# A change to a kernel

A Trainium2 kernel in Tile. Each change is traced through the code before it is run; then its result is given, and at the end why.

## The inputs

The reference program's inputs, by name, type and shape:

~~~text
L0_attn_x: float32 [16, 512, 256]
L0_attn_ln1_g: float32 [256]
L0_attn_ln1_b: float32 [256]
L0_attn_ln2_g: float32 [256]
L0_attn_ln2_b: float32 [256]
L0_attn_W_qkv: float32 [256, 768]
L0_attn_W_O: float32 [256, 256]
L0_attn_b_O: float32 [256]
L0_attn_W_ug: float32 [256, 384]
L0_attn_b_ug: float32 [384]
L0_attn_B_w: float32 [256, 128]
L0_attn_A: float32 [128]
L0_attn_C_w: float32 [128, 256]
L0_attn_mlp_W1: float32 [256, 1024]
L0_attn_mlp_b1: float32 [1024]
L0_attn_mlp_W2: float32 [1024, 256]
L0_attn_mlp_b2: float32 [256]
L0_ffn_gate_w: float32 [256, 8]
L0_ffn_dense_1_w: float32 [8, 1024, 256]
L0_ffn_dense_1_b: float32 [8, 1024]
L0_ffn_dense_2_w: float32 [8, 256, 512]
L0_ffn_dense_2_b: float32 [8, 256]
L0_c: float32 [16, 256]
L0_wmod: float32 [256, 1536]
~~~

## The kernel

This version passes the check below. Parts that the changes do not touch are left out, as marked.

~~~python
from contextlib import ExitStack
import concourse.bass as bass
import concourse.tile as tile
from concourse import mybir
from concourse._compat import with_exitstack
from concourse.masks import make_identity
F32 = mybir.dt.float32
I32 = mybir.dt.int32
AF = mybir.ActivationFunctionType
ALU = mybir.AluOpType
AX = mybir.AxisListType
PSUM = bass.MemoryType.PSUM
DRAM = bass.MemoryType.DRAM
P = 128
D = 256
KC = D // P
HEADS = 16
DH = D // HEADS
WIN = 64
S_DIM = 128
SEQ = 512
NT = SEQ // P
NWIN = SEQ // WIN
MLP = 4 * D
NE = 8
FF = 512
FC = FF // P
LIMIT = 9.0
ALPHA = 1.702
EPS = 1e-5
NEG = -1.0e30
TS = 256
TS_LOG = 8
TOKENS = 16 * SEQ
NTOK = TOKENS // P
CAP = TS + TOKENS
NTILE = (2 * TOKENS + NE * (TS - 1)) // TS
NROW = NE * CAP + (NE + 1) * TS
@with_exitstack
def block_kernel(
    ctx: ExitStack,
    tc: tile.TileContext,
# ... lines 43 to 62 left out
):
    nc = tc.nc
    NB = x.shape[0]
    const = ctx.enter_context(tc.tile_pool(name="const", bufs=1))
    dram = ctx.enter_context(tc.tile_pool(name="dram", bufs=1, space=DRAM))
    ident = const.tile([P, P], F32, name="ident")
    make_identity(nc, ident)
    eps = const.tile([P, 1], F32, name="eps")
    nc.vector.memset(eps, EPS)
    mod_d = dram.tile([NB, 6, D], F32, name="mod_d")
    h_d = dram.tile([TOKENS, 2 * D], F32, name="h_d")
    place_d = dram.tile([NROW, 2], F32, name="place_d")
    out_rows = out.rearrange("b s d -> (b s) d")
    w = ctx.enter_context(tc.tile_pool(name="w", bufs=1))
    wexp = ctx.enter_context(tc.tile_pool(name="wexp", bufs=2))
    with tc.tile_pool(name="zero", bufs=1) as zp:
        zero = zp.tile([P, NE * CAP * 2 // P], F32, name="zero")
        nc.vector.memset(zero, 0.0)
        nc.sync.dma_start(
            out=place_d[: NE * CAP, :].rearrange("(p r) c -> p (r c)", p=P), in_=zero
        )
        idle = zp.tile([P, NE + 1, 2, 2], F32, name="idle")
# ... lines 85 to 92 left out
    ones = w.tile([P, P], F32, name="ones")
    nc.vector.memset(ones, 1.0)
    one8 = w.tile([P, NE], F32, name="one8")
    nc.vector.memset(one8, 1.0)
    lower = w.tile([P, P], F32, name="lower")
# ... lines 98 to 102 left out
    tok0 = w.tile([P, NTOK], F32, name="tok0")
# ... lines 104 to 107 left out
    jcol = w.tile([P, NTILE], F32, name="jcol")
# ... lines 109 to 112 left out
    rev = w.tile([P, NT, NE], F32, name="rev")
    first_place = w.tile([P, NT, NE], F32, name="first_place")
# ... lines 115 to 117 left out
    seen = w.tile([P, NE], F32, name="seen")
    nc.gpsimd.memset(seen, 0.0)
    gate_sb = w.tile([P, KC, NE], F32, name="gate_sb")
    nc.sync.dma_start(out=gate_sb, in_=gate_w)
    eb2 = w.tile([NE, D], F32, name="eb2")
    nc.sync.dma_start(out=eb2, in_=e_b2)
    with tc.tile_pool(name="mod", bufs=1) as mp, tc.tile_pool(
        name="mod_ps", bufs=1, space=PSUM
    ) as mps:
        cT_sb = mp.tile([P, KC, NB], F32, name="cT_sb")
        nc.sync.dma_start(out=cT_sb, in_=cT)
        wm = mp.tile([P, KC, 6 * D], F32, name="wm")
        nc.sync.dma_start(out=wm, in_=wmod)
        sg = mp.tile([P, KC, NB], F32, name="sg")
        nc.scalar.activation(sg, cT_sb, AF.Sigmoid)
        sc = mp.tile([P, KC, NB], F32, name="sc")
        nc.vector.tensor_mul(sc, cT_sb, sg)
        mod = mp.tile([NB, 6, D], F32, name="mod")
        for i in range(3):
            pm = mps.tile([NB, 2, D], F32, tag="pm", bufs=2, name=f"pm{i}")
# ... lines 138 to 146 left out
        m6 = mp.tile([NB, 6, D], F32, name="m6")
        for dst, src in ((0, 0), (3, 3)):
            nc.vector.tensor_copy(m6[:, dst, :], mod[:, src, :])
            nc.vector.tensor_scalar_add(m6[:, dst + 1, :], mod[:, src + 1, :], 1.0)
        for src in (2, 5):
            mag = mp.tile([NB, D], F32, tag="mag", bufs=2, name=f"mag{src}")
            nc.scalar.activation(mag, mod[:, src, :], AF.Abs)
            nc.vector.tensor_scalar_max(mag, mag, 0.25)
            sgn = mp.tile([NB, D], F32, tag="sgn", bufs=2, name=f"sgn{src}")
# ... lines 156 to 159 left out
    def mean_rstd(pool, src, tag):
        st = pool.tile([P, NT, nc.vector.BN_STATS_DIM], F32, tag="st", name=f"st_{tag}")
        mv = pool.tile([P, NT, nc.vector.BN_AGGR_DIM], F32, tag="mv", name=f"mv_{tag}")
        for t in range(NT):
            nc.vector.bn_stats(st[:, t, :], src[:, t, :])
            nc.vector.bn_aggr(mv[:, t, :], st[:, t, :])
        rs = pool.tile([P, NT], F32, tag="rs", name=f"rs_{tag}")
        nc.scalar.activation(rs, mv[:, :, 1], AF.Sqrt, bias=eps)
        nc.vector.reciprocal(rs, rs)
        return mv, rs
    def normalize(dst, src, mv, rs):
        for t in range(NT):
            nc.vector.tensor_scalar(
                dst[:, t, :], src[:, t, :], mv[:, t, 0:1], rs[:, t : t + 1], ALU.subtract, ALU.mult
            )
    with ExitStack() as p1:
        w1p = p1.enter_context(tc.tile_pool(name="w1", bufs=1))
        sb = p1.enter_context(tc.tile_pool(name="sb1", bufs=2))
        small = p1.enter_context(tc.tile_pool(name="small1", bufs=3))
        ps = p1.enter_context(tc.tile_pool(name="ps1", bufs=2, space=PSUM))
        def load(ap, name):
            t = w1p.tile(list(ap.shape), F32, name=name)
            nc.sync.dma_start(out=t, in_=ap)
            return t
# ... lines 184 to 190 left out
        b1_sb = load(b1, "b1_sb")
        mw1_sb = load(mw1, "mw1_sb")
        mw2_sb = load(mw2, "mw2_sb")
        row_sb = w1p.tile([P, 3, D], F32, name="row_sb")
        nc.sync.dma_start(out=row_sb, in_=rows.partition_broadcast(P))
        wcn_sb = w1p.tile([P, D], F32, name="wcn_sb")
        nc.scalar.mul(wcn_sb, wc_sb, -1.0)
        wd_sb = w1p.tile([P, KC, S_DIM], F32, name="wd_sb")
        nc.vector.tensor_add(wd_sb, wub_sb[:, 0], wub_sb[:, 1])
        a_bc = w1p.tile([P, SEQ], F32, name="a_bc")
        nc.vector.tensor_copy(a_bc, a_sb.to_broadcast([P, SEQ]))
        mask = w1p.tile([P, 2 * WIN], F32, name="mask")
        nc.gpsimd.memset(mask, 0.0)
        for half in range(2):
# ... lines 205 to 213 left out
        mask0 = w1p.tile([P, 2 * WIN], F32, name="mask0")
        nc.gpsimd.tensor_copy(mask0, mask)
        nc.gpsimd.memset(mask0[0:WIN, 0:WIN], NEG)
        blk = w1p.tile([P, P // DH], F32, name="blk")
# ... lines 218 to 226 left out
        par = w1p.tile([P, 2], F32, name="par")
# ... lines 228 to 230 left out
        def to_features(src, dst, scale_i, off, b):
            for k in range(KC):
                pt = ps.tile([P, SEQ], F32, tag="mm", name=f"pt_{scale_i}_{b}_{k}")
                for t in range(NT):
                    nc.tensor.transpose(
                        pt[:, t * P : (t + 1) * P], src[:, t, k * P : (k + 1) * P], ident
                    )
                nc.scalar.activation(
                    dst[:, k, off : off + SEQ],
                    pt,
                    AF.Identity,
                    bias=cols_sb[:, scale_i + 1, k : k + 1],
                    scale=cols_sb[:, scale_i, k : k + 1],
                )
        def front(b):
            t = {}
            t["x"] = x_sb = sb.tile([P, NT, D], F32, tag="x", name=f"x_{b}")
            nc.sync.dma_start(out=x_sb, in_=x[b].rearrange("(t p) d -> p t d", p=P))
            t["rows"] = mr = sb.tile([P, 6, D], F32, tag="mr", name=f"mr_{b}")
            nc.sync.dma_start(out=mr, in_=mod_d[b].partition_broadcast(P))
            t["h"] = h = sb.tile([P, NT, D], F32, tag="h", name=f"h_{b}")
            normalize(h, x_sb, *mean_rstd(small, x_sb, f"a{b}"))
            nc.gpsimd.tensor_mul(h, h, mr[:, 1, :].unsqueeze(1).to_broadcast([P, NT, D]))
            nc.gpsimd.tensor_add(h, h, mr[:, 0, :].unsqueeze(1).to_broadcast([P, NT, D]))
            xn = sb.tile([P, NT, D], F32, tag="xn", bufs=1, name=f"xn_{b}")
            normalize(xn, h, *mean_rstd(small, h, f"b{b}"))
            t["xnT"] = xnT = sb.tile([P, KC, WIN + SEQ], F32, tag="xnT", bufs=1, name=f"xnT_{b}")
            nc.gpsimd.memset(xnT[:, :, 0:WIN], 0.0)
            to_features(xn, xnT, 0, WIN, b)
            t["q"] = q = sb.tile([P, 2, KC, SEQ], F32, tag="q", bufs=1, name=f"q_{b}")
            t["k"] = kT = sb.tile([P, KC, WIN + SEQ], F32, tag="k", name=f"k_{b}")
            nc.gpsimd.memset(kT[:, :, 0:WIN], 0.0)
            for c in range(2 * KC):
                pq = ps.tile([P, SEQ], F32, tag="mm", name=f"pq_{b}_{c}")
                for k in range(KC):
                    nc.tensor.matmul(
                        pq, wqkv_sb[:, k, c * P : (c + 1) * P], xnT[:, k, WIN:],
                        start=(k == 0), stop=(k == KC - 1),
                    )
                if c < KC:
                    nc.vector.tensor_scalar_mul(q[:, 0, c, :], pq, par[:, 0:1])
                    nc.scalar.activation(q[:, 1, c, :], pq, AF.Identity, scale=par[:, 1:2])
                else:
                    nc.scalar.copy(kT[:, c - KC, WIN:], pq)
            t["v"] = v = sb.tile([P, NWIN, D], F32, tag="v", bufs=1, name=f"v_{b}")
            for n in range(0, NWIN, 2):
                pv = ps.tile([P, 2, D], F32, tag="mm", name=f"pv_{b}_{n}")
                for i in range(2):
                    for k in range(KC):
                        nc.tensor.matmul(
                            pv[:, i, :],
                            xnT[:, k, (n + i) * WIN : (n + i + 2) * WIN],
                            wqkv_sb[:, k, 2 * D : 3 * D],
                            start=(k == 0), stop=(k == KC - 1),
                        )
                if n % 4:
                    nc.vector.tensor_copy(v[:, n : n + 2, :], pv)
                else:
                    nc.scalar.copy(v[:, n : n + 2, :], pv)
            pd = ps.tile([P, SEQ], F32, tag="mm", name=f"pd_{b}")
            for k in range(KC):
                nc.tensor.matmul(
                    pd, wd_sb[:, k, :], xnT[:, k, WIN:], start=(k == 0), stop=(k == KC - 1)
                )
            dr = sb.tile([P, SEQ], F32, tag="dr", bufs=1, name=f"dr_{b}")
            nc.scalar.activation(dr, pd, AF.Identity, bias=cols_sb[:, 4, 0:1])
            t["s"] = s = sb.tile([P, SEQ], F32, tag="s", name=f"s_{b}")
            nc.vector.tensor_tensor_scan(s, a_bc, dr, 0.0, ALU.mult, ALU.add)
            t["g"] = g = sb.tile([P, NT, D], F32, tag="g", name=f"g_{b}")
            for tt in range(0, NT, 2):
                pg = ps.tile([P, 2, D], F32, tag="mm", name=f"pg_{b}_{tt}")
                for i in range(2):
                    for k in range(KC):
                        nc.tensor.matmul(
                            pg[:, i, :],
                            xnT[:, k, WIN + (tt + i) * P : WIN + (tt + i + 1) * P],
# ... lines 307 to 309 left out
                nc.vector.tensor_add(
                    g[:, tt : tt + 2, :], pg, row_sb[:, 0, :].unsqueeze(1).to_broadcast([P, 2, D])
                )
            nc.scalar.activation(g, g, AF.Sigmoid)
            return t
        def scores(b, t, qt, j):
            q, kT = t["q"], t["k"]
            rs = slice(32 * j, 32 * j + 32)
            sc = ps.tile([P, 4, 2 * WIN], F32, tag="sc", name=f"sc_{b}_{qt}_{j}")
            for c in range(KC):
                for e in range(2):
                    for half in range(2):
                        n = 2 * qt + half
                        nc.tensor.matmul(
                            sc[half * WIN : (half + 1) * WIN, 2 * c + e, :],
                            q[rs, e, c, n * WIN : (n + 1) * WIN],
                            kT[rs, c, n * WIN : (n + 2) * WIN],
                            start=True, stop=True,
                        )
            sm = sb.tile([P, 4, 2 * WIN], F32, tag="sm", bufs=3, name=f"sm_{b}_{qt}_{j}")
            mk = mask0 if qt == 0 else mask
            nc.vector.tensor_add(sm, sc, mk.unsqueeze(1).to_broadcast([P, 4, 2 * WIN]))
            nm = small.tile([P, 4], F32, tag="nm", name=f"nm_{b}_{qt}_{j}")
            nc.vector.tensor_reduce(out=nm, in_=sm, axis=AX.X, op=ALU.max, negate=True)
            return sm, nm
        def attend(b, t, qt, j, sm, nm, sums, po):
            for i in range(4):
                hd = (i // 2) * (HEADS // KC) + 2 * j + i % 2
                nc.scalar.activation(
                    sm[:, i, :], sm[:, i, :], AF.Exp, bias=nm[:, i : i + 1],
                    accum_out=sums[:, hd : hd + 1],
                )
            pp = ps.tile([P, 4, P], F32, tag="pp", name=f"pp_{b}_{qt}_{j}")
            for i in range(4):
                nc.tensor.transpose(pp[:, i, :], sm[:, i, :], ident)
            pT = sb.tile([P, 4, P], F32, tag="pT", bufs=3, name=f"pT_{b}_{qt}_{j}")
            if j % 2:
                nc.scalar.copy(pT, pp)
            else:
                nc.vector.tensor_copy(pT, pp)
            for i in range(4):
                hd = (i // 2) * (HEADS // KC) + 2 * j + i % 2
                for half in range(2):
                    nc.tensor.matmul(
                        po[half * WIN : (half + 1) * WIN, hd * DH : (hd + 1) * DH],
                        pT[:, i, half * WIN : (half + 1) * WIN],
                        t["v"][:, 2 * qt + half, hd * DH : (hd + 1) * DH],
                        start=True, stop=True,
                    )
        def attention(b, t):
            x2 = t["x2"] = sb.tile([P, NT, D], F32, tag="x2", name=f"x2_{b}")
            units = [(qt, j) for qt in range(NT) for j in range(4)]
            ahead = {0: scores(b, t, *units[0])}
            for u, (qt, j) in enumerate(units):
                if u + 1 < len(units):
                    ahead[u + 1] = scores(b, t, *units[u + 1])
                if j == 0:
                    sums = small.tile([P, HEADS], F32, tag="sums", name=f"sums_{b}_{qt}")
                    po = ps.tile([P, D], F32, tag="po", bufs=1, name=f"po_{b}_{qt}")
                attend(b, t, qt, j, *ahead.pop(u), sums, po)
                if j == 3:
                    mix(b, t, qt, sums, po, x2)
        def mix(b, t, qt, sums, po, x2):
            nc.vector.reciprocal(sums, sums)
            o = sb.tile([P, D], F32, tag="o", name=f"o_{b}_{qt}")
            nc.vector.tensor_mul(
                o.rearrange("p (h e) -> p h e", e=DH),
                po.rearrange("p (h e) -> p h e", e=DH),
                sums.unsqueeze(2).to_broadcast([P, HEADS, DH]),
            )
            pt = ps.tile([P, KC, P], F32, tag="pp", name=f"pot_{b}_{qt}")
            for c in range(KC):
                nc.tensor.transpose(pt[:, c, :], o[:, c * P : (c + 1) * P], ident)
            oT = sb.tile([P, KC, P], F32, tag="oT", name=f"oT_{b}_{qt}")
            nc.scalar.copy(oT, pt)
            pa = ps.tile([P, 2, D], F32, tag="pa", bufs=1, name=f"pa_{b}_{qt}")
            st = t["s"][:, qt * P : (qt + 1) * P]
            for c in range(KC):
                nc.tensor.matmul(pa[:, 0, :], oT[:, c, :], wo_sb[:, c, :], start=(c == 0), stop=False)
            nc.tensor.matmul(pa[:, 0, :], st, wcn_sb, start=False, stop=True)
            nc.tensor.matmul(pa[:, 1, :], st, wc_sb, start=True, stop=True)
            d = sb.tile([P, D], F32, tag="d", name=f"d_{b}_{qt}")
            nc.vector.tensor_add(d, pa[:, 0, :], row_sb[:, 1, :])
            nc.vector.tensor_mul(d, d, t["g"][:, qt, :])
            nc.vector.tensor_add(d, d, pa[:, 1, :])
            nc.gpsimd.tensor_add(x2[:, qt, :], d, t["h"][:, qt, :])
        def back(b, t):
            x2, mr = t["x2"], t["rows"]
            xn = sb.tile([P, NT, D], F32, tag="xn", bufs=1, name=f"xn2_{b}")
            normalize(xn, x2, *mean_rstd(small, x2, f"c{b}"))
            hT = sb.tile([P, KC, SEQ], F32, tag="hT", bufs=1, name=f"hT_{b}")
            to_features(xn, hT, 2, 0, b)
            nc.gpsimd.tensor_add(x2, x2, row_sb[:, 2, :].unsqueeze(1).to_broadcast([P, NT, D]))
            m = sb.tile([P, MLP // P, SEQ], F32, tag="m", bufs=1, name=f"m_{b}")
            for f in range(MLP // P):
                pm = ps.tile([P, SEQ], F32, tag="mm", name=f"pmlp_{b}_{f}")
                for k in range(KC):
                    nc.tensor.matmul(
                        pm, mw1_sb[:, k, f * P : (f + 1) * P], hT[:, k, :],
                        start=(k == 0), stop=(k == KC - 1),
                    )
                nc.scalar.activation(m[:, f, :], pm, AF.Gelu, bias=b1_sb[:, f : f + 1])
            for tt in range(0, NT, 2):
                py = ps.tile([P, 2, D], F32, tag="mm", name=f"py_{b}_{tt}")
                for i in range(2):
                    for f in range(MLP // P):
                        nc.tensor.matmul(
                            py[:, i, :],
                            m[:, f, (tt + i) * P : (tt + i + 1) * P],
                            mw2_sb[:, f, :],
                            start=(f == 0), stop=(f == MLP // P - 1),
                        )
                nc.vector.tensor_add(x2[:, tt : tt + 2, :], py, x2[:, tt : tt + 2, :])
            nc.gpsimd.tensor_mul(x2, x2, mr[:, 2, :].unsqueeze(1).to_broadcast([P, NT, D]))
            nc.gpsimd.tensor_add(x2, x2, t["x"])
        def one_hot(lg, tag):
            mx = small.tile([P, NT], F32, tag="mx", name=f"mx_{tag}")
            nc.vector.tensor_reduce(out=mx, in_=lg, axis=AX.X, op=ALU.max)
            oh = small.tile([P, NT, NE], F32, tag="oh", name=f"oh_{tag}")
            nc.vector.tensor_tensor(oh, lg, mx.unsqueeze(2).to_broadcast([P, NT, NE]), ALU.is_equal)
            nc.vector.tensor_mul(oh, oh, rev)
            first = small.tile([P, NT], F32, tag="first", name=f"first_{tag}")
            nc.vector.tensor_reduce(out=first, in_=oh, axis=AX.X, op=ALU.max)
            nc.vector.tensor_tensor(oh, oh, first.unsqueeze(2).to_broadcast([P, NT, NE]), ALU.is_equal)
            return mx, oh
        def others(pl, both, pr):
            far = float(NROW)
            nr = small.tile([P, NT, NE], F32, tag="nr", bufs=1, name="nr")
            nc.vector.tensor_sub(nr, tok0[:, :NT].unsqueeze(2).to_broadcast([P, NT, NE]), pr)
            over = small.tile([P, NT, NE], F32, tag="over", bufs=1, name="over")
# ... lines 440 to 443 left out
            ni = small.tile([P, NT, NE], I32, tag="ni", bufs=1, name="ni")
            nc.vector.tensor_scalar_add(ni, nr, -float(TS))
            none = small.tile([P, NT, 2], F32, tag="none", bufs=1, name="none")
            nc.gpsimd.memset(none, 0.0)
            nc.gpsimd.tensor_copy(none[:, :, 0], tok0[:, :NT])
            for e in range(NE):
                for i in range(NT):
                    nc.gpsimd.indirect_dma_start(
                        out=place_d,
                        out_offset=bass.IndirectOffsetOnAxis(ap=ni[:, i, e : e + 1], axis=0),
                        in_=none[:, i, :], in_offset=None,
                        bounds_check=NROW - 1, oob_is_err=False,
                    )
        def route(b, t):
            x2, mr = t["x2"], t["rows"]
            hn = sb.tile([P, NT, D], F32, tag="xn", bufs=1, name=f"hn_{b}")
            normalize(hn, x2, *mean_rstd(small, x2, f"d{b}"))
            nc.gpsimd.tensor_mul(hn, hn, mr[:, 4, :].unsqueeze(1).to_broadcast([P, NT, D]))
            nc.gpsimd.tensor_add(hn, hn, mr[:, 3, :].unsqueeze(1).to_broadcast([P, NT, D]))
            mine = h_d[b * SEQ : (b + 1) * SEQ, :].rearrange("(t p) d -> p t d", p=P)
            nc.sync.dma_start(out=mine[:, :, :D], in_=hn)
            nc.sync.dma_start(
                out=mine[:, :, D:], in_=mr[:, 5, :].unsqueeze(1).to_broadcast([P, NT, D])
            )
            hT = sb.tile([P, KC, SEQ], F32, tag="hT", bufs=1, name=f"hTg_{b}")
            for k in range(KC):
                pt = ps.tile([P, SEQ], F32, tag="mm", name=f"ptg_{b}_{k}")
                for i in range(NT):
                    nc.tensor.transpose(
                        pt[:, i * P : (i + 1) * P], hn[:, i, k * P : (k + 1) * P], ident
                    )
                nc.scalar.copy(hT[:, k, :], pt)
            pg = ps.tile([P, NT, NE], F32, tag="mm", name=f"pgate_{b}")
            for i in range(NT):
                for k in range(KC):
                    nc.tensor.matmul(
                        pg[:, i, :], hT[:, k, i * P : (i + 1) * P], gate_sb[:, k, :],
                        start=(k == 0), stop=(k == KC - 1),
                    )
            lg = small.tile([P, NT, NE], F32, tag="lg", name=f"lg_{b}")
            nc.vector.tensor_copy(lg, pg)
            m1, oh1 = one_hot(lg, f"{b}_0")
            rest = small.tile([P, NT, NE], F32, tag="rest", name=f"rest_{b}")
            nc.vector.scalar_tensor_tensor(rest, oh1, NEG, lg, ALU.mult, ALU.add)
            m2, oh2 = one_hot(rest, f"{b}_1")
            pl = small.tile([P, 2, NT, 2], F32, tag="pl", name=f"pl_{b}")
            r1, r2 = pl[:, 0, :, 1], pl[:, 1, :, 1]
            dl = small.tile([P, NT], F32, tag="dl", name=f"dl_{b}")
            nc.vector.tensor_sub(dl, m2, m1)
            nc.scalar.activation(dl, dl, AF.Exp)
            den = small.tile([P, NT], F32, tag="den", name=f"den_{b}")
# ... lines 495 to 499 left out
            both = small.tile([P, NT, NE], F32, tag="both", name=f"both_{b}")
            nc.vector.tensor_add(both, oh1, oh2)
            ahead = small.tile([P, NT, NE], F32, tag="ahead", name=f"ahead_{b}")
            nc.gpsimd.tensor_copy(ahead[:, 0, :], seen)
            for i in range(1, NT):
                nc.gpsimd.tensor_add(ahead[:, i, :], ahead[:, i - 1, :], both[:, i - 1, :])
            nc.gpsimd.tensor_add(seen, ahead[:, NT - 1, :], both[:, NT - 1, :])
            pr = ps.tile([P, NT, NE], F32, tag="mm", name=f"prank_{b}")
            nc.tensor.matmul(pr, lower, both, start=True, stop=False)
            nc.tensor.matmul(pr, ones, ahead, start=False, stop=True)
            at = small.tile([P, NT, NE], F32, tag="at", name=f"at_{b}")
            nc.vector.tensor_add(at, pr, first_place)
            slot = small.tile([P, 2, NT], I32, tag="slot", name=f"slot_{b}")
            for c, oh in ((0, oh1), (1, oh2)):
                pick = small.tile([P, NT, NE], F32, tag="pick", name=f"pick_{b}_{c}")
                nc.vector.tensor_mul(pick, at, oh)
                sf = small.tile([P, NT], F32, tag="sf", name=f"sf_{b}_{c}")
# ... lines 517 to 527 left out
            wt = small.tile([P, NT, NE], F32, tag="wt", name=f"wt_{b}")
            nc.vector.tensor_mul(wt, oh1, r1.unsqueeze(2).to_broadcast([P, NT, NE]))
            nc.vector.tensor_mul(oh2, oh2, r2.unsqueeze(2).to_broadcast([P, NT, NE]))
            nc.vector.tensor_add(wt, wt, oh2)
            pw = ps.tile([NE, NT, P], F32, tag="mm", name=f"pw_{b}")
            for i in range(NT):
                nc.tensor.transpose(pw[:, i, :], wt[:, i, :], ident)
            wT = sb.tile([NE, NT, P], F32, tag="wT", bufs=1, name=f"wT_{b}")
            nc.vector.tensor_copy(wT, pw)
            for tt in range(0, NT, 2):
                pb = ps.tile([P, 2, D], F32, tag="mm", name=f"pb_{b}_{tt}")
                for i in range(2):
                    nc.tensor.matmul(pb[:, i, :], wT[:, tt + i, :], eb2, start=True, stop=True)
                bias = sb.tile([P, 2, D], F32, tag="bias", bufs=1, name=f"bias_{b}_{tt}")
                nc.vector.tensor_mul(bias, pb, mr[:, 5, :].unsqueeze(1).to_broadcast([P, 2, D]))
                nc.gpsimd.tensor_add(x2[:, tt : tt + 2, :], x2[:, tt : tt + 2, :], bias)
            nc.sync.dma_start(out=out[b].rearrange("(t p) d -> p t d", p=P), in_=x2)
        cur = front(0)
        for b in range(NB):
            attention(b, cur)
            nxt = front(b + 1) if b + 1 < NB else None
            back(b, cur)
            route(b, cur)
            cur = nxt
    with ExitStack() as p2:
        sb = p2.enter_context(tc.tile_pool(name="sb2", bufs=2))
        ps = p2.enter_context(tc.tile_pool(name="ps2", bufs=1, space=PSUM))
        pc = ps.tile([P, NE], F32, tag="aux", bufs=2, name="pc")
        nc.tensor.matmul(pc, ones, seen, start=True, stop=True)
        cnt = w.tile([P, NE], I32, name="cnt")
        nc.vector.tensor_scalar_add(cnt, pc, float(TS - 1))
        nc.vector.tensor_single_scalar(cnt, cnt, TS_LOG, ALU.arith_shift_right)
        nt = w.tile([P, NE], F32, name="nt")
        nc.vector.tensor_copy(nt, cnt)
        upto = w.tile([P, NE], F32, name="upto")
        nc.vector.tensor_tensor_scan(upto, one8, nt, 0.0, ALU.mult, ALU.add)
        past = w.tile([P, NTILE, NE], F32, name="past")
        nc.vector.tensor_tensor(
            past,
            upto.unsqueeze(1).to_broadcast([P, NTILE, NE]),
            jcol.unsqueeze(2).to_broadcast([P, NTILE, NE]),
            ALU.is_le,
        )
        ej = w.tile([P, NTILE], F32, name="ej")
        nc.vector.tensor_reduce(out=ej, in_=past, axis=AX.X, op=ALU.add)
        eji = w.tile([P, NTILE], I32, name="eji")
        nc.vector.tensor_scalar_min(eji, ej, float(NE - 1))
        adv = w.tile([P, NE], F32, name="adv")
        nc.vector.tensor_scalar(adv, nt, -float(TS), float(CAP), ALU.mult, ALU.add)
        hop = w.tile([P, NTILE, NE], F32, name="hop")
        nc.vector.tensor_mul(hop, past, adv.unsqueeze(1).to_broadcast([P, NTILE, NE]))
        rowj = w.tile([P, NTILE], F32, name="rowj")
        nc.vector.tensor_reduce(out=rowj, in_=hop, axis=AX.X, op=ALU.add)
        rowi = w.tile([P, NTILE], I32, name="rowi")
        nc.vector.scalar_tensor_tensor(rowi, jcol, float(TS), rowj, ALU.mult, ALU.add)
        last_load = []
        def register(cell, top):
            with ExitStack() as order:
                if last_load:
                    order.enter_context(tc.issue_after(last_load[0].ins))
                return nc.sync.value_load(cell, min_val=0, max_val=top)
        def weights(j):
            e = register(eji[0:1, j : j + 1], NE - 1)
            w1 = wexp.tile([P, KC, 2, FF], F32, tag="w1", name=f"we1_{j}")
# ... lines 592 to 594 left out
            b1 = sb.tile([P, 2, FC], F32, tag="b1", bufs=3, name=f"be1_{j}")
# ... lines 596 to 598 left out
            w2 = wexp.tile([P, FC, D], F32, tag="w2", name=f"we2_{j}")
# ... lines 600 to 606 left out
        def gather(j):
            r = register(rowi[0:1, j : j + 1], NROW - 2 * TS)
            mt = sb.tile([P, 2, 2, 2], F32, tag="mt", bufs=4, name=f"mt_{j}")
# ... lines 610 to 616 left out
            gi = sb.tile([P, 2], I32, tag="gi", bufs=4, name=f"gi_{j}")
            nc.gpsimd.tensor_copy(gi, mt[:, :, 0])
            rows = []
            for h in range(2):
                hr = sb.tile([P, 2 * D], F32, tag=f"hr{h}", bufs=5, name=f"hr_{j}_{h}")
# ... lines 622 to 626 left out
            real = sb.tile([P, 2], F32, tag="real", bufs=4, name=f"real_{j}")
            nc.gpsimd.tensor_single_scalar(real, mt[:, :, 1], 0.0, ALU.is_gt)
            so = sb.tile([P, 2], F32, tag="so", bufs=4, name=f"so_{j}")
            nc.gpsimd.tensor_sub(so, mt[:, :, 0], before[:, :, 0])
            nc.gpsimd.tensor_mul(so, so, real)
            si = sb.tile([P, 2], I32, tag="si", bufs=4, name=f"si_{j}")
# ... lines 633 to 635 left out
        def hidden(j, w1, b1, rows):
            pt = ps.tile([P, KC, TS], F32, tag="aux", bufs=2, name=f"ptt_{j}")
# ... lines 638 to 642 left out
            hT = sb.tile([P, KC, TS], F32, tag="hT2", name=f"hT2_{j}")
            nc.scalar.copy(hT, pt)
            act = sb.tile([P, FC, TS], F32, tag="act", name=f"act_{j}")
            for ff in range(0, FC, 2):
                g = sb.tile([P, 2, TS], F32, tag="g2", name=f"g2_{j}_{ff}")
                v = sb.tile([P, 2, TS], F32, tag="v2", name=f"v2_{j}_{ff}")
                for s, dst in ((0, g), (1, v)):
                    pgv = ps.tile([P, 2, TS], F32, tag="pgv", bufs=4, name=f"pgv_{j}_{ff}_{s}")
# ... lines 651 to 663 left out
                sg = sb.tile([P, 2, TS], F32, tag="sg2", name=f"sg2_{j}_{ff}")
# ... lines 665 to 670 left out
        def combine(j, act, mt, w2, si, rows):
            py = ps.tile([P, 2, D], F32, tag="py", bufs=2, name=f"pye_{j}")
# ... lines 673 to 679 left out
            for h in range(2):
                y = sb.tile([P, D], F32, tag=f"y{h}", name=f"y_{j}_{h}")
# ... lines 682 to 691 left out
                for prev in last_adds:
                    tc.add_manual_dep(adds[h].ins, prev.ins.name, landed)
# ... lines 694 to 698 left out
        nxt = weights(0)
        tokens[1] = gather(1)
        late = None
        for j in range(NTILE):
# ... lines 703 to 708 left out
            if late is not None:
                late()
            def late(j=j, act=act, mt=mt, w2=w2, si=si, rows=rows):
                combine(j, act, mt, w2, si, rows)
        late()
def kernel(**inputs):
# ... lines 715 to 717 left out
    a = {k: np.asarray(v) for k, v in inputs.items()}
    def at(name):
        return a["L0_attn_" + name]
    def ff(name):
        return a["L0_ffn_" + name]
    def chunked(m):
        return m.reshape(-1, P, *m.shape[1:]).swapaxes(0, 1)
    x = at("x")
# ... lines 726 to 753 left out
    aps = [
        nc.dram_tensor(f"in_{k}", v.shape, mybir.dt.from_np(v.dtype), kind="ExternalInput").ap()
        for k, v in args.items()
    ]
    out = nc.dram_tensor("out_0", x.shape, F32, kind="ExternalOutput").ap()
# ... lines 759 to 763 left out
~~~

## The check

Each version is built for the chip and then run in the instruction-level simulator with its race detector on. The run must end, and the outputs must be finite and agree with the reference within bounds. A version can fail by a data race, a semaphore race, a deadlock, NaN or inf, wrong values, a read of memory that it has not written, or a refusal by the build. The simulator fills memory that was never written with NaN and refuses most reads of bytes that still belong to an earlier tile. Tile gives a tile its slot at its first write; tiles of one tag take their slots in the order in which the code first writes them, while other ready work may be reordered; a deadlock over slots is found when the kernel is built.

## Change 1, to the kernel above

~~~diff
--- before.py
+++ after.py
@@ -29,6 +29,8 @@
 ALPHA = 1.702
 EPS = 1e-5
 NEG = -1.0e30
+T_FRONT, T_ATTN, T_BACK, T_ROUTE = 21.2, 35.0, 29.8, 4.8
+PAUSE = 6.0
 TS = 256
 TS_LOG = 8
 TOKENS = 16 * SEQ
@@ -74,7 +76,6 @@
     place_d = dram.tile([NROW, 2], F32, name="place_d")
     out_rows = out.rearrange("b s d -> (b s) d")
     w = ctx.enter_context(tc.tile_pool(name="w", bufs=1))
-    wexp = ctx.enter_context(tc.tile_pool(name="wexp", bufs=2))
     with tc.tile_pool(name="zero", bufs=1) as zp:
         zero = zp.tile([P, NE * CAP * 2 // P], F32, name="zero")
         nc.vector.memset(zero, 0.0)
@@ -242,22 +243,23 @@
                     bias=cols_sb[:, scale_i + 1, k : k + 1],
                     scale=cols_sb[:, scale_i, k : k + 1],
                 )
-        def front(b):
-            t = {}
-            t["x"] = x_sb = sb.tile([P, NT, D], F32, tag="x", name=f"x_{b}")
+        def front(b, t):
+            x_sb = sb.tile([P, NT, D], F32, tag="x", name=f"x_{b}")
             nc.sync.dma_start(out=x_sb, in_=x[b].rearrange("(t p) d -> p t d", p=P))
-            t["rows"] = mr = sb.tile([P, 6, D], F32, tag="mr", name=f"mr_{b}")
-            nc.sync.dma_start(out=mr, in_=mod_d[b].partition_broadcast(P))
+            mr = sb.tile([P, 2, D], F32, tag="mra", name=f"mra_{b}")
+            nc.sync.dma_start(out=mr, in_=mod_d[b, 0:2].partition_broadcast(P))
             t["h"] = h = sb.tile([P, NT, D], F32, tag="h", name=f"h_{b}")
             normalize(h, x_sb, *mean_rstd(small, x_sb, f"a{b}"))
             nc.gpsimd.tensor_mul(h, h, mr[:, 1, :].unsqueeze(1).to_broadcast([P, NT, D]))
             nc.gpsimd.tensor_add(h, h, mr[:, 0, :].unsqueeze(1).to_broadcast([P, NT, D]))
-            xn = sb.tile([P, NT, D], F32, tag="xn", bufs=1, name=f"xn_{b}")
+            xn = sb.tile([P, NT, D], F32, tag="xn", name=f"xn_{b}")
             normalize(xn, h, *mean_rstd(small, h, f"b{b}"))
-            t["xnT"] = xnT = sb.tile([P, KC, WIN + SEQ], F32, tag="xnT", bufs=1, name=f"xnT_{b}")
+            yield 0.0
+            xnT = sb.tile([P, KC, WIN + SEQ], F32, tag="xnT", bufs=1, name=f"xnT_{b}")
             nc.gpsimd.memset(xnT[:, :, 0:WIN], 0.0)
             to_features(xn, xnT, 0, WIN, b)
-            t["q"] = q = sb.tile([P, 2, KC, SEQ], F32, tag="q", bufs=1, name=f"q_{b}")
+            yield 1.4
+            t["q"] = q = sb.tile([P, 2, KC, SEQ], F32, tag="q", name=f"q_{b}")
             t["k"] = kT = sb.tile([P, KC, WIN + SEQ], F32, tag="k", name=f"k_{b}")
             nc.gpsimd.memset(kT[:, :, 0:WIN], 0.0)
             for c in range(2 * KC):
@@ -272,7 +274,9 @@
                     nc.scalar.activation(q[:, 1, c, :], pq, AF.Identity, scale=par[:, 1:2])
                 else:
                     nc.scalar.copy(kT[:, c - KC, WIN:], pq)
-            t["v"] = v = sb.tile([P, NWIN, D], F32, tag="v", bufs=1, name=f"v_{b}")
+                yield 1.8
+            t["v"] = v = sb.tile([P, NWIN, HEADS, DH + 1], F32, tag="v", name=f"v_{b}")
+            nc.gpsimd.memset(v[:, :, :, DH : DH + 1], 1.0)
             for n in range(0, NWIN, 2):
                 pv = ps.tile([P, 2, D], F32, tag="mm", name=f"pv_{b}_{n}")
                 for i in range(2):
@@ -283,10 +287,13 @@
                             wqkv_sb[:, k, 2 * D : 3 * D],
                             start=(k == 0), stop=(k == KC - 1),
                         )
+                dst = v[:, n : n + 2, :, 0:DH]
+                src = pv.rearrange("p n (h e) -> p n h e", e=DH)
                 if n % 4:
-                    nc.vector.tensor_copy(v[:, n : n + 2, :], pv)
+                    nc.vector.tensor_copy(dst, src)
                 else:
-                    nc.scalar.copy(v[:, n : n + 2, :], pv)
+                    nc.scalar.copy(dst, src)
+                yield 1.8
             pd = ps.tile([P, SEQ], F32, tag="mm", name=f"pd_{b}")
             for k in range(KC):
                 nc.tensor.matmul(
@@ -296,6 +303,7 @@
             nc.scalar.activation(dr, pd, AF.Identity, bias=cols_sb[:, 4, 0:1])
             t["s"] = s = sb.tile([P, SEQ], F32, tag="s", name=f"s_{b}")
             nc.vector.tensor_tensor_scan(s, a_bc, dr, 0.0, ALU.mult, ALU.add)
+            yield 1.8
             t["g"] = g = sb.tile([P, NT, D], F32, tag="g", name=f"g_{b}")
             for tt in range(0, NT, 2):
                 pg = ps.tile([P, 2, D], F32, tag="mm", name=f"pg_{b}_{tt}")
@@ -310,8 +318,8 @@
                 nc.vector.tensor_add(
                     g[:, tt : tt + 2, :], pg, row_sb[:, 0, :].unsqueeze(1).to_broadcast([P, 2, D])
                 )
+                yield 1.8
             nc.scalar.activation(g, g, AF.Sigmoid)
-            return t
         def scores(b, t, qt, j):
             q, kT = t["q"], t["k"]
             rs = slice(32 * j, 32 * j + 32)
@@ -332,13 +340,9 @@
             nm = small.tile([P, 4], F32, tag="nm", name=f"nm_{b}_{qt}_{j}")
             nc.vector.tensor_reduce(out=nm, in_=sm, axis=AX.X, op=ALU.max, negate=True)
             return sm, nm
-        def attend(b, t, qt, j, sm, nm, sums, po):
+        def attend(b, t, qt, j, sm, nm, po):
             for i in range(4):
-                hd = (i // 2) * (HEADS // KC) + 2 * j + i % 2
-                nc.scalar.activation(
-                    sm[:, i, :], sm[:, i, :], AF.Exp, bias=nm[:, i : i + 1],
-                    accum_out=sums[:, hd : hd + 1],
-                )
+                nc.scalar.activation(sm[:, i, :], sm[:, i, :], AF.Exp, bias=nm[:, i : i + 1])
             pp = ps.tile([P, 4, P], F32, tag="pp", name=f"pp_{b}_{qt}_{j}")
             for i in range(4):
                 nc.tensor.transpose(pp[:, i, :], sm[:, i, :], ident)
@@ -351,30 +355,31 @@
                 hd = (i // 2) * (HEADS // KC) + 2 * j + i % 2
                 for half in range(2):
                     nc.tensor.matmul(
-                        po[half * WIN : (half + 1) * WIN, hd * DH : (hd + 1) * DH],
+                        po[half * WIN : (half + 1) * WIN, hd, :],
                         pT[:, i, half * WIN : (half + 1) * WIN],
-                        t["v"][:, 2 * qt + half, hd * DH : (hd + 1) * DH],
+                        t["v"][:, 2 * qt + half, hd, :],
                         start=True, stop=True,
                     )
         def attention(b, t):
-            x2 = t["x2"] = sb.tile([P, NT, D], F32, tag="x2", name=f"x2_{b}")
+            x2 = t["x2"] = sb.tile([P, NT, D], F32, tag="x2", bufs=3, name=f"x2_{b}")
             units = [(qt, j) for qt in range(NT) for j in range(4)]
             ahead = {0: scores(b, t, *units[0])}
             for u, (qt, j) in enumerate(units):
                 if u + 1 < len(units):
                     ahead[u + 1] = scores(b, t, *units[u + 1])
                 if j == 0:
-                    sums = small.tile([P, HEADS], F32, tag="sums", name=f"sums_{b}_{qt}")
-                    po = ps.tile([P, D], F32, tag="po", bufs=1, name=f"po_{b}_{qt}")
-                attend(b, t, qt, j, *ahead.pop(u), sums, po)
+                    po = ps.tile([P, HEADS, DH + 1], F32, tag="po", bufs=1, name=f"po_{b}_{qt}")
+                attend(b, t, qt, j, *ahead.pop(u), po)
                 if j == 3:
-                    mix(b, t, qt, sums, po, x2)
-        def mix(b, t, qt, sums, po, x2):
-            nc.vector.reciprocal(sums, sums)
+                    mix(b, t, qt, po, x2)
+                yield T_ATTN / len(units)
+        def mix(b, t, qt, po, x2):
+            sums = small.tile([P, HEADS], F32, tag="sums", name=f"sums_{b}_{qt}")
+            nc.vector.reciprocal(sums, po[:, :, DH])
             o = sb.tile([P, D], F32, tag="o", name=f"o_{b}_{qt}")
             nc.vector.tensor_mul(
                 o.rearrange("p (h e) -> p h e", e=DH),
-                po.rearrange("p (h e) -> p h e", e=DH),
+                po[:, :, 0:DH],
                 sums.unsqueeze(2).to_broadcast([P, HEADS, DH]),
             )
             pt = ps.tile([P, KC, P], F32, tag="pp", name=f"pot_{b}_{qt}")
@@ -394,34 +399,49 @@
             nc.vector.tensor_add(d, d, pa[:, 1, :])
             nc.gpsimd.tensor_add(x2[:, qt, :], d, t["h"][:, qt, :])
         def back(b, t):
-            x2, mr = t["x2"], t["rows"]
-            xn = sb.tile([P, NT, D], F32, tag="xn", bufs=1, name=f"xn2_{b}")
+            x2 = t["x2"]
+            t["rows"] = mr = sb.tile([P, 4, D], F32, tag="mrb", name=f"mrb_{b}")
+            nc.sync.dma_start(out=mr, in_=mod_d[b, 2:6].partition_broadcast(P))
+            xr = sb.tile([P, NT, D], F32, tag="xr", bufs=1, name=f"xr_{b}")
+            nc.sync.dma_start(out=xr, in_=x[b].rearrange("(t p) d -> p t d", p=P))
+            xn = sb.tile([P, NT, D], F32, tag="xn", name=f"xn2_{b}")
             normalize(xn, x2, *mean_rstd(small, x2, f"c{b}"))
+            yield 0.0
             hT = sb.tile([P, KC, SEQ], F32, tag="hT", bufs=1, name=f"hT_{b}")
             to_features(xn, hT, 2, 0, b)
             nc.gpsimd.tensor_add(x2, x2, row_sb[:, 2, :].unsqueeze(1).to_broadcast([P, NT, D]))
-            m = sb.tile([P, MLP // P, SEQ], F32, tag="m", bufs=1, name=f"m_{b}")
-            for f in range(MLP // P):
-                pm = ps.tile([P, SEQ], F32, tag="mm", name=f"pmlp_{b}_{f}")
-                for k in range(KC):
-                    nc.tensor.matmul(
-                        pm, mw1_sb[:, k, f * P : (f + 1) * P], hT[:, k, :],
-                        start=(k == 0), stop=(k == KC - 1),
-                    )
-                nc.scalar.activation(m[:, f, :], pm, AF.Gelu, bias=b1_sb[:, f : f + 1])
-            for tt in range(0, NT, 2):
+            yield 1.4
+            H = SEQ // 2
+            for half in range(2):
+                m = sb.tile([P, MLP // P, H], F32, tag="m", bufs=1, name=f"m_{b}_{half}")
+                for f in range(0, MLP // P, 2):
+                    pm = ps.tile([P, 2, H], F32, tag="mm", name=f"pmlp_{b}_{half}_{f}")
+                    for i in range(2):
+                        for k in range(KC):
+                            nc.tensor.matmul(
+                                pm[:, i, :], mw1_sb[:, k, (f + i) * P : (f + i + 1) * P],
+                                hT[:, k, half * H : (half + 1) * H],
+                                start=(k == 0), stop=(k == KC - 1),
+                            )
+                    for i in range(2):
+                        nc.vector.tensor_scalar_add(
+                            m[:, f + i, :], pm[:, i, :], b1_sb[:, f + i : f + i + 1]
+                        )
+                    yield 1.8
+                nc.scalar.activation(m, m, AF.Gelu)
+                yield 0.0
+                tt = 2 * half
                 py = ps.tile([P, 2, D], F32, tag="mm", name=f"py_{b}_{tt}")
                 for i in range(2):
                     for f in range(MLP // P):
                         nc.tensor.matmul(
-                            py[:, i, :],
-                            m[:, f, (tt + i) * P : (tt + i + 1) * P],
-                            mw2_sb[:, f, :],
+                            py[:, i, :], m[:, f, i * P : (i + 1) * P], mw2_sb[:, f, :],
                             start=(f == 0), stop=(f == MLP // P - 1),
                         )
+                    yield 3.5
                 nc.vector.tensor_add(x2[:, tt : tt + 2, :], py, x2[:, tt : tt + 2, :])
-            nc.gpsimd.tensor_mul(x2, x2, mr[:, 2, :].unsqueeze(1).to_broadcast([P, NT, D]))
-            nc.gpsimd.tensor_add(x2, x2, t["x"])
+            nc.gpsimd.tensor_mul(x2, x2, mr[:, 0, :].unsqueeze(1).to_broadcast([P, NT, D]))
+            nc.gpsimd.tensor_add(x2, x2, xr)
         def one_hot(lg, tag):
             mx = small.tile([P, NT], F32, tag="mx", name=f"mx_{tag}")
             nc.vector.tensor_reduce(out=mx, in_=lg, axis=AX.X, op=ALU.max)
@@ -456,15 +476,16 @@
                     )
         def route(b, t):
             x2, mr = t["x2"], t["rows"]
-            hn = sb.tile([P, NT, D], F32, tag="xn", bufs=1, name=f"hn_{b}")
+            hn = sb.tile([P, NT, D], F32, tag="xn", name=f"hn_{b}")
             normalize(hn, x2, *mean_rstd(small, x2, f"d{b}"))
-            nc.gpsimd.tensor_mul(hn, hn, mr[:, 4, :].unsqueeze(1).to_broadcast([P, NT, D]))
-            nc.gpsimd.tensor_add(hn, hn, mr[:, 3, :].unsqueeze(1).to_broadcast([P, NT, D]))
+            nc.gpsimd.tensor_mul(hn, hn, mr[:, 2, :].unsqueeze(1).to_broadcast([P, NT, D]))
+            nc.gpsimd.tensor_add(hn, hn, mr[:, 1, :].unsqueeze(1).to_broadcast([P, NT, D]))
             mine = h_d[b * SEQ : (b + 1) * SEQ, :].rearrange("(t p) d -> p t d", p=P)
             nc.sync.dma_start(out=mine[:, :, :D], in_=hn)
             nc.sync.dma_start(
-                out=mine[:, :, D:], in_=mr[:, 5, :].unsqueeze(1).to_broadcast([P, NT, D])
+                out=mine[:, :, D:], in_=mr[:, 3, :].unsqueeze(1).to_broadcast([P, NT, D])
             )
+            yield 0.0
             hT = sb.tile([P, KC, SEQ], F32, tag="hT", bufs=1, name=f"hTg_{b}")
             for k in range(KC):
                 pt = ps.tile([P, SEQ], F32, tag="mm", name=f"ptg_{b}_{k}")
@@ -473,6 +494,7 @@
                         pt[:, i * P : (i + 1) * P], hn[:, i, k * P : (k + 1) * P], ident
                     )
                 nc.scalar.copy(hT[:, k, :], pt)
+            yield 1.4
             pg = ps.tile([P, NT, NE], F32, tag="mm", name=f"pgate_{b}")
             for i in range(NT):
                 for k in range(KC):
@@ -480,6 +502,7 @@
                         pg[:, i, :], hT[:, k, i * P : (i + 1) * P], gate_sb[:, k, :],
                         start=(k == 0), stop=(k == KC - 1),
                     )
+            yield 0.7
             lg = small.tile([P, NT, NE], F32, tag="lg", name=f"lg_{b}")
             nc.vector.tensor_copy(lg, pg)
             m1, oh1 = one_hot(lg, f"{b}_0")
@@ -504,6 +527,7 @@
             for i in range(1, NT):
                 nc.gpsimd.tensor_add(ahead[:, i, :], ahead[:, i - 1, :], both[:, i - 1, :])
             nc.gpsimd.tensor_add(seen, ahead[:, NT - 1, :], both[:, NT - 1, :])
+            yield 0.0
             pr = ps.tile([P, NT, NE], F32, tag="mm", name=f"prank_{b}")
             nc.tensor.matmul(pr, lower, both, start=True, stop=False)
             nc.tensor.matmul(pr, ones, ahead, start=False, stop=True)
@@ -529,56 +553,81 @@
             nc.vector.tensor_mul(wt, oh1, r1.unsqueeze(2).to_broadcast([P, NT, NE]))
             nc.vector.tensor_mul(oh2, oh2, r2.unsqueeze(2).to_broadcast([P, NT, NE]))
             nc.vector.tensor_add(wt, wt, oh2)
+            yield 0.0
             pw = ps.tile([NE, NT, P], F32, tag="mm", name=f"pw_{b}")
             for i in range(NT):
                 nc.tensor.transpose(pw[:, i, :], wt[:, i, :], ident)
             wT = sb.tile([NE, NT, P], F32, tag="wT", bufs=1, name=f"wT_{b}")
             nc.vector.tensor_copy(wT, pw)
+            yield 0.7
             for tt in range(0, NT, 2):
                 pb = ps.tile([P, 2, D], F32, tag="mm", name=f"pb_{b}_{tt}")
                 for i in range(2):
                     nc.tensor.matmul(pb[:, i, :], wT[:, tt + i, :], eb2, start=True, stop=True)
                 bias = sb.tile([P, 2, D], F32, tag="bias", bufs=1, name=f"bias_{b}_{tt}")
-                nc.vector.tensor_mul(bias, pb, mr[:, 5, :].unsqueeze(1).to_broadcast([P, 2, D]))
+                nc.vector.tensor_mul(bias, pb, mr[:, 3, :].unsqueeze(1).to_broadcast([P, 2, D]))
                 nc.gpsimd.tensor_add(x2[:, tt : tt + 2, :], x2[:, tt : tt + 2, :], bias)
+                yield 1.0
             nc.sync.dma_start(out=out[b].rearrange("(t p) d -> p t d", p=P), in_=x2)
-        cur = front(0)
-        for b in range(NB):
-            attention(b, cur)
-            nxt = front(b + 1) if b + 1 < NB else None
-            back(b, cur)
-            route(b, cur)
-            cur = nxt
+        def weave(parts):
+            parts = [[gen, total, 0.0, 0.0] for gen, total in parts]
+            now = 0.0
+            while parts:
+                ready = [p for p in parts if p[3] <= now] or [min(parts, key=lambda p: p[3])]
+                part = min(ready, key=lambda p: p[2] / p[1])
+                took = next(part[0], None)
+                if took is None:
+                    parts.remove(part)
+                elif took:
+                    part[2] += took
+                    now += took
+                else:
+                    part[3] = now + PAUSE
+        seqs = [{} for _ in range(NB)]
+        weave([(front(0, seqs[0]), T_FRONT)])
+        for b in range(NB + 2):
+            parts = []
+            if b < NB:
+                parts.append((attention(b, seqs[b]), T_ATTN))
+            if 0 <= b - 2:
+                parts.append((route(b - 2, seqs[b - 2]), T_ROUTE))
+            if 0 <= b - 1 < NB:
+                parts.append((back(b - 1, seqs[b - 1]), T_BACK))
+            if b + 1 < NB:
+                parts.append((front(b + 1, seqs[b + 1]), T_FRONT))
+            weave(parts)
     with ExitStack() as p2:
+        one = p2.enter_context(tc.tile_pool(name="one2", bufs=1))
+        wexp = p2.enter_context(tc.tile_pool(name="wexp", bufs=2))
         sb = p2.enter_context(tc.tile_pool(name="sb2", bufs=2))
         ps = p2.enter_context(tc.tile_pool(name="ps2", bufs=1, space=PSUM))
         pc = ps.tile([P, NE], F32, tag="aux", bufs=2, name="pc")
         nc.tensor.matmul(pc, ones, seen, start=True, stop=True)
-        cnt = w.tile([P, NE], I32, name="cnt")
+        cnt = one.tile([P, NE], I32, name="cnt")
         nc.vector.tensor_scalar_add(cnt, pc, float(TS - 1))
         nc.vector.tensor_single_scalar(cnt, cnt, TS_LOG, ALU.arith_shift_right)
-        nt = w.tile([P, NE], F32, name="nt")
+        nt = one.tile([P, NE], F32, name="nt")
         nc.vector.tensor_copy(nt, cnt)
-        upto = w.tile([P, NE], F32, name="upto")
+        upto = one.tile([P, NE], F32, name="upto")
         nc.vector.tensor_tensor_scan(upto, one8, nt, 0.0, ALU.mult, ALU.add)
-        past = w.tile([P, NTILE, NE], F32, name="past")
+        past = one.tile([P, NTILE, NE], F32, name="past")
         nc.vector.tensor_tensor(
             past,
             upto.unsqueeze(1).to_broadcast([P, NTILE, NE]),
             jcol.unsqueeze(2).to_broadcast([P, NTILE, NE]),
             ALU.is_le,
         )
-        ej = w.tile([P, NTILE], F32, name="ej")
+        ej = one.tile([P, NTILE], F32, name="ej")
         nc.vector.tensor_reduce(out=ej, in_=past, axis=AX.X, op=ALU.add)
-        eji = w.tile([P, NTILE], I32, name="eji")
+        eji = one.tile([P, NTILE], I32, name="eji")
         nc.vector.tensor_scalar_min(eji, ej, float(NE - 1))
-        adv = w.tile([P, NE], F32, name="adv")
+        adv = one.tile([P, NE], F32, name="adv")
         nc.vector.tensor_scalar(adv, nt, -float(TS), float(CAP), ALU.mult, ALU.add)
-        hop = w.tile([P, NTILE, NE], F32, name="hop")
+        hop = one.tile([P, NTILE, NE], F32, name="hop")
         nc.vector.tensor_mul(hop, past, adv.unsqueeze(1).to_broadcast([P, NTILE, NE]))
-        rowj = w.tile([P, NTILE], F32, name="rowj")
+        rowj = one.tile([P, NTILE], F32, name="rowj")
         nc.vector.tensor_reduce(out=rowj, in_=hop, axis=AX.X, op=ALU.add)
-        rowi = w.tile([P, NTILE], I32, name="rowi")
+        rowi = one.tile([P, NTILE], I32, name="rowi")
         nc.vector.scalar_tensor_tensor(rowi, jcol, float(TS), rowj, ALU.mult, ALU.add)
         last_load = []
         def register(cell, top):
~~~

### Trace

**Step 1. Hunks in order.**
- Constants `T_FRONT` to `PAUSE` are added; they only drive trace order.
- `wexp` leaves the outer scope and reopens in `p2`. `cnt` to `rowi` move from `w` to `one`.
- `front(b, t)` becomes a generator. `mr` shrinks to `[P, 2, D]` (tag `mra`), `xn` and `q` get 2 buffers, and `v` becomes `[P, NWIN, HEADS, DH + 1]` with a ones column.
- `attend`/`mix`: the sum comes from `po[:, :, DH]` instead of `accum_out`. `x2` has 3 buffers.
- `back` is a generator. It loads `mrb` (rows 2 to 5) and `xr`, splits the MLP in halves, and adds the bias on VectorE before one Gelu.
- `route` is a generator with `mr` indices lowered by 2.
- `weave` interleaves attention(b), route(b-2), back(b-1) and front(b+1).

**Step 2. Space.** Per partition inside `p1`, these grow: `xn` +4 KiB, `q` +8, `v` from 8 to 17 (+9), `x2` +4, `xr` +4. `m` falls by 8, and `mr` at 12 KiB becomes 4 + 8. The net growth is 21 KiB. `wexp` held 2 × (8 + 4) = 24 KiB and is no longer live there. The total does not grow. In PSUM, `mm`, `sc` and `pp` take two banks each and `po`, `pa` one each, which makes 8. `po` is 16·17·4 = 1088 bytes, inside a bank.

**Step 3. Row sums through `po`.** Does the ones column have a writer before the `po` matmuls? `nc.gpsimd.memset(v[:, :, :, DH : DH + 1], 1.0)` writes it in SBUF, and columns 0 to 15 come from `dst = v[:, n : n + 2, :, 0:DH]`. The matmul output `po[half*WIN:..., hd, :]` is 17 columns, disjoint per head, each with `start=True, stop=True`, so clearing bits of the bank destroys no partial sum. `nc.vector.reciprocal(sums, po[:, :, DH])` is one PSUM input on VectorE, which is legal. The sum over all 128 keys per query equals the former `accum_out`.

**Step 4. Modulation indices.** `mod_d[b, 2:6]` makes old rows 2, 3, 4, 5 into 0, 1, 2, 3. `back` uses 0, `route` uses 2, 1, 3, 3. These agree with the old 2, 4, 3, 5, 5. `t["rows"]` is set in back(b-1), one trip before route reads it. `t["h"]`, `t["s"]`, `t["g"]` and `t["v"]` are set by front one trip before attention.

**Step 5. MLP halves.** Half 0 reads `hT[:, k, 0:256]`, and its `m` columns 0 to 255 feed token tiles 0 and 1, with `tt = 0`. Half 1 covers 256 to 511 and `tt = 2`. Bias added first and then Gelu is the same function. In `pm` the groups for i = 0 and i = 1 are sequential, so neither `start` breaks an open sum. `py` stays live over `yield 3.5`, but other generators write other `mm` tiles, hence other banks.

**Step 6. Run `weave` for b = 2, the first trip with all four parts.** The list order is attention, route(0), back(1), front(3).
- now = 0, all fractions 0: attention takes 35/16 = 2.1875.
- Route, fraction 0, is picked: it writes `hn` (tag `xn`) and yields 0.0. `took` is falsy but not None, so its wake time is 8.1875.
- Back writes `xn2_1` and yields 0.0, same wake time. Front writes `xn_3`, same.
- Attention alone is ready: 4.375, 6.5625, 8.75, at fraction 0.25.
- At 8.75 all are ready. Route, 0, is first: `ptg_0_0`, `ptg_0_1`, both copied into `hTg_0`; yields 1.4. Its fraction is 0.292 and now = 10.15.
- Back, 0: `hT_1` and `to_features(xn, hT, 2, 0, b)`; yields 1.4, fraction 0.047.
- Front, 0: `to_features(xn, xnT, ...)`; yields 1.4, fraction 0.066.
- Back, 0.047, is next: the first `pmlp`. Route at 0.292 is behind attention, back and front, so its gate matmuls come later.

**Step 7. Three tiles of tag `xn` against two slots.** `xn_3` is the third, so its first write waits for the release of `hn_0` or `xn2_1`. The readers of `hn_0` are the two DMAs to `h_d` and the transposes into `ptg_0_*`. They need `mm` slots that come before any of front's. Nothing in that chain depends on `xn_3`. This wait alone can end, provided ready work is taken past it.

**Step 8. Tag `hT`, one slot, with tag `mm`, two slots.** The first writes of `hT` occur in code order: `hTg_0`, then `hT_1`. `hT_1` can get its slot only after all readers of `hTg_0` are done. Those readers are `pg[:, i, :], hT[:, k, i * P : (i + 1) * P], gate_sb[:, k, :]`, writing `pgate_0`, a tile of tag `mm`. Can `pgate_0` get an `mm` slot before `hT_1` is written?

The `mm` order from step 6 is `ptg_0_0`, `ptg_0_1`, then back's `pt_2_1_0`, `pt_2_1_1`, then front's two `pt`, then `pmlp`, and only later `pgate_0`. The two `ptg` slots free once copied to `hTg_0`. Back's `pt_2_1_0` and `pt_2_1_1` then take both `mm` slots through their transposes. Each is released only by its `nc.scalar.activation(dst[:, k, off : off + SEQ], pt, ...)`, whose destination is `hT_1`. That tile has no slot while `hTg_0` lives.

The circle is therefore closed: `pgate_0` needs an `mm` slot; both are held by back's `pt`; these drain only into `hT_1`; `hT_1` needs the slot of `hTg_0`; `hTg_0` is freed only by the matmuls into `pgate_0`.

**Step 9. Does reordering escape it?** Other ready work may move, but tiles of one tag are first written in code order, so `pgate_0` cannot overtake `pt_2_1_0` or `pt_2_1_1`. Nor can `hT_1` precede `hTg_0`. `bufs=1` on `hT` is printed for both tiles, and `ps1` has `bufs=2` with no override on `mm`. The omitted lines of `route` lie after the gate matmuls and cannot supply an earlier release. In the former code route ran to its end before the next user of `hT`, so this overlap is new.

**Step 10. Remaining places.** Trips 0 and 1 have no route, so `hT` has a single user there. `m` is used by back alone, `xnT` by front alone and `wT` by route alone. `x2` with three buffers covers attention(b), back(b-1) and route(b-2). In `p2` the moved tiles keep their writers and shapes.

**Step 11. Weighing.** The arithmetic, indices, operands and space hold. The slot cycle of step 8 follows from the trace order, which is fixed in Python, so it occurs on every schedule and is met while the kernel is built. The forecast is a deadlock over the slots of `hT` and `mm` in trip b = 2.

Verdict before the run: it deadlocks (chance of passing: 6 in 100).

### Result

The version deadlocked.

~~~text
DeadlockException: Deadlock detected!
Tile mrb_2_3097 (needed by I-3098, InstDMACopy from kernel.py::404) is waiting for a slot of tag 'mrb' of pool 'sb1' (bufs=2); all of that tag's slots are held by mrb_0_1119, mrb_1_1992.
Tile xnT_4_3303 (needed by I-3304, InstMemset from kernel.py::259) is waiting for a slot of tag 'xnT' of pool 'sb1' (bufs=1); all of that tag's slots are held by xnT_3_2198.
Tile xr_2_3099 (needed by I-3100, InstDMACopy from kernel.py::406) is waiting for a slot of tag 'xr' of pool 'sb1' (bufs=1); all of that tag's slots are held by xr_1_1994.
Tile hT_1_2184 (needed by I-2190, InstActivation from kernel.py::239) is waiting for a slot of tag 'hT' of pool 'sb1' (bufs=1); all of that tag's slots are held by hTg_0_2171.
Tile x_6_5113 (needed by I-5114, InstDMACopy from kernel.py::248) is waiting for a slot of tag 'x' of pool 'sb1' (bufs=2); all of that tag's slots are held by x_4_3119, x_5_4116.
Tile mra_6_5115 (needed by I-5116, InstDMACopy from kernel.py::250) is waiting for a slot of tag 'mra' of pool 'sb1' (bufs=2); all of that tag's slots are held by mra_4_3121, mra_5_4118.
Tile pt_0_3_0_2200 (needed by I-2201, InstMatmult from kernel.py::236) is waiting for a slot of tag 'mm' of pool 'ps1' (bufs=2); all of that tag's slots are held by pt_2_1_0_2185, pt_2_1_1_2191.
Tile k_5_4323 (needed by I-4324, InstMemset from kernel.py::264) is waiting for a slot of tag 'k' of pool 'sb1' (bufs=2); all of that tag's slots are held by k_3_2221, k_4_3326.
Tile v_5_4480 (needed by I-4481, InstMemset from kernel.py::279) is waiting for a slot of tag 'v' of pool 'sb1' (bufs=2); all of that tag's slots are held by v_3_2378, v_4_3483.
If the tiles on a line above must be live at the same time, raise bufs= for their tag or give some of them another tag.
  line 808, in kernel: with tile.TileContext(nc) as tc:
~~~

## Trying a fix

Step 8 found it: `hT_1_2184` waits for `hTg_0_2171`, and `pt_2_1_0_2185` and `pt_2_1_1_2191` hold `mm`. Route's `yield 1.4` lets back in before the gate matmuls. Deleting it makes `hTg` filled and read in one piece, without more space.

~~~diff
--- before.py
+++ after.py
@@ -495,5 +495,4 @@
                     )
                 nc.scalar.copy(hT[:, k, :], pt)
-            yield 1.4
             pg = ps.tile([P, NT, NE], F32, tag="mm", name=f"pgate_{b}")
             for i in range(NT):
~~~

The `mm` order becomes two `ptg`, `pgate`, then back's `pt`, so `hTg` is released without a later tile. In every shared trip route wakes with back and is listed first, so back's long-lived `hT` never precedes `hTg`. Route's fraction becomes 0.7/4.8, about 0.146, and its `lg` copy precedes back's `py` at 0.289. Space is unchanged. The three `xn` users on two slots and a hidden numerical fault remain as risks. Chance of passing: 87 in 100.

The patched version passed the check.

The run confirms that the order `ptg`, `pgate`, then back's `pt` breaks the circle; it was not run on a chip. The patch cures the fault. It gives up the place where `weave` could put other work between route's copies and its gate matmuls, and route now yields 3.4 in all while `T_ROUTE` stays 4.8. A tag of its own for `hTg` would break this circle too, for 4 KiB more per partition; that version was not run.

## Why change 1 failed

The rule comes from the statement of the check: tiles of one tag are first written in code order, so a tile whose slot is freed by readers that write a later tile of a second tag can be stranded by the tiles between. Before the change the same two users shared `hT`, but `back` and `route` each ran to their end before the next began.

On a chip. The build stops while the instructions are being ordered, so no program exists and nothing reaches a chip.

The trace in hindsight. Step 8 decided it, on the trace order worked out in step 6.

Step 7 is false in "the two DMAs to `h_d`" as readers of `hn_0`: one DMA has `in_=hn`, while the other reads `mr[:, 3, :]`. Its finding stands: no `xn` tile waits in the message, and the patched version, with the same three users on two slots, passed.

Step 10 is false in "Trips 0 and 1 have no route, so `hT` has a single user there": trip 0 runs only attention(0) and front(1), so `hT` has no user; trip 1 has back(0).

The space sum, +21 KiB against the 24 KiB of `wexp`, recounts correctly.

To carry over. When stages that ran one after another are interleaved, list each tag that two of them share, those with one slot first. Check whether the readers that free it need a slot of another shared tag already held by tiles that drain only into the first.
